# A change to a kernel

A Trainium2 kernel in raw Bass. Each change is traced through the code before it is run; then its result is given, and at the end why.

## The inputs

From the reference program:

~~~python
kernel_name = 'mk_gnn_resnorm_d4_gnn_r16_9a7dcf'
~~~

The reference program's inputs, by name, type and shape:

~~~text
x: float32 [6250, 128]
src: int32 [100000]
dst: int32 [100000]
edge_attr_128: float32 [100000, 128]
edge_weight: float32 [100000]
L0_gnn_W1: float32 [128, 64]
L0_gnn_b1: float32 [64]
L0_gnn_W2: float32 [64, 128]
L0_gnn_b2: float32 [128]
L1_gnn_W: float32 [128, 128]
L1_gnn_b: float32 [128]
L2_gnn_enc_W: float32 [128, 128]
L2_gnn_enc_b: float32 [128]
L2_gnn_W1: float32 [5, 128, 256]
L2_gnn_b1: float32 [5, 256]
L2_gnn_bn1_g: float32 [5, 256]
L2_gnn_bn1_b: float32 [5, 256]
L2_gnn_W2: float32 [5, 256, 128]
L2_gnn_b2: float32 [5, 128]
L2_gnn_bn_g: float32 [5, 128]
L2_gnn_bn_b: float32 [5, 128]
L3_gnn_Wq1: float32 [128, 128]
L3_gnn_bq1: float32 [128]
L3_gnn_Wk1: float32 [128, 128]
L3_gnn_bk1: float32 [128]
L3_gnn_Wv1: float32 [128, 128]
L3_gnn_bv1: float32 [128]
L3_gnn_We1: float32 [1, 128]
L3_gnn_Ws1: float32 [128, 128]
L3_gnn_bs1: float32 [128]
L3_gnn_Wq2: float32 [128, 128]
L3_gnn_bq2: float32 [128]
L3_gnn_Wk2: float32 [128, 128]
L3_gnn_bk2: float32 [128]
L3_gnn_Wv2: float32 [128, 128]
L3_gnn_bv2: float32 [128]
L3_gnn_We2: float32 [1, 128]
L3_gnn_Ws2: float32 [128, 128]
L3_gnn_bs2: float32 [128]
~~~

## The kernel

This version passes the check below. Parts that the changes do not touch are left out, as marked.

~~~python
import concourse.bass as bass
import concourse.mybir as mybir
from contextlib import ExitStack
F32 = mybir.dt.float32
I32 = mybir.dt.int32
BF16 = mybir.dt.bfloat16
I16 = mybir.dt.int16
ALU = mybir.AluOpType
ACT = mybir.ActivationFunctionType
AX = mybir.AxisListType
P = 128
N, E, D, HID = 6250, 100000, 128, 64
LAYERS, HEADS, HEAD = 5, 4, 32
EDGE_TILES = -(-E // P)
NODE_TILES = -(-N // P)
WINDOWS = NODE_TILES + 1
COLS = WINDOWS * P
GROUP = 4
RING = 4
# ... lines 20 to 23 left out
KCOLS = KBLOCKS * P
CHUNK = 400
CHUNKS = COLS // CHUNK
FULL = N // CHUNK
TURN = 5
STEPS = WINDOWS // TURN
SLOTS = 4
# ... lines 31 to 40 left out
        self.sem = ctx.enter_context(nc.semaphore(name))
        self.base = credit
        self.credit = credit
    def at(self, n):
        return self.base + n
    def passed(self, n):
        self.base += n
class Ctx:
    pass
def _setup(ctx, nc):
# ... lines 51 to 57 left out
    c.C = sb("bigC", [P, COLS])
    c.DE = sb("bigDE", [P, 2 * COLS])
    c.D = c.DE[:, 0:COLS]
# ... lines 61 to 63 left out
    c.gbuf, c.ebuf, c.sel = (
# ... lines 65 to 69 left out
    c.idx = sb("idx", [P, RING, GROUP], I32)
    c.srcK = sb("srcK", [P, KCOLS], I32)
    c.relK = sb("relK", [P, KCOLS])
# ... lines 73 to 76 left out
    c.ones = sb("ones", [P, P])
    c.bias = sb("bias", [P, 3, D])
    c.iota = sb("iota", [P, P])
    c.small = sb("small", [P, 64])
    c.eps = sb("eps", [P, 1])
    c.node = sb("node", [P, NODE_TILES])
    c.idx_dense = sb("idx_dense", [P, GROUP], I32)
# ... lines 84 to 94 left out
    def gate(name, credit=CREDIT):
        g = Gate(ctx, nc, name, credit)
        c.gates[name] = g
        return g
    c.index = gate("index")
    c.select = gate("select")
    c.joined = gate("joined")
    c.message = gate("message")
    c.product = gate("product")
    c.added = gate("added")
# ... lines 105 to 111 left out
    c.meaned = gate("meaned")
    c.small_dve = gate("small_dve")
    c.small_pe = gate("small_pe")
    c.small_pool = gate("small_pool")
    c.tick_pe = gate("tick_pe")
    c.tick_act = gate("tick_act")
    c.tick_dve = gate("tick_dve")
    c.tick_pool = gate("tick_pool")
    c.tick_sp = gate("tick_sp")
    c.staged = gate("staged")
    c.cleared = gate("cleared")
    c.applied = gate("applied")
    c.keyed = gate("keyed")
    c.expanded = gate("expanded")
    c.fed = gate("fed")
    c.counted = gate("counted")
    c.told = gate("told")
    c.high = gate("high")
# ... lines 130 to 135 stand in the diff
    c.dense_attr = gate("dense_attr", 0)
    c.dense_row = gate("dense_row", 0)
    c.source = [gate(f"source{i}", 0) for i in range(2)]
    c.row = [gate(f"row{i}", 0) for i in range(2)]
    c.gathered = [gate(f"gathered{i}", 0) for i in range(RING)]
    c.attrs = [gate(f"attrs{i}", 0) for i in range(RING)]
    c.loaded = gate("loaded", 0)
    c.stored = [gate(f"stored{i}", 0) for i in range(SLOTS)]
    c.spilled = [gate(f"spilled{i}", 0) for i in range(RING)]
    c.moved = gate("moved", 0)
    c.whole = gate("whole")
    c.names = [0]
    def name(what):
        c.names[0] += 1
        return f"{what}_{c.names[0]}"
    c.name = name
    return c
def _hold(eng, gate, n, tick=None):
    v = gate.at(n)
    eng.wait_ge(gate.sem, v)
    if tick is not None and not isinstance(v, int):
        eng.sem_inc(tick.sem, 1)
# ... lines 158 to 161 left out
def _start(c, ins):
# ... lines 163 to 169 left out
    for i in (0, 1):
        loads.append((c.We[:, i, :], ins[f"L3_gnn_We{i + 1}"].to_broadcast([P, D])))
    with nc.Block() as block:
# ... lines 173 to 182 left out
        def _(e):
# ... lines 184 to 186 left out
            e.memset(c.ones[:, :], 1.0)
            e.memset(c.eps[:, :], EPS)
    with nc.Block() as block:
        @block.gpsimd
        def _(e):
            _small(c, e, c.small_pool, 1, lambda: e.iota(
                c.idx[:, :, :].rearrange("p a b -> p (a b)"), [[1, RING * GROUP]], base=0, channel_multiplier=0))
# ... lines 194 to 197 left out
            _small(c, e, c.small_pool, 1, lambda: e.iota(c.iota[:, :], [[1, P]], base=0, channel_multiplier=0,
                                                          allow_small_or_imprecise_dtypes=True))
            _small(c, e, c.small_pool, 1, lambda: e.iota(c.node[:, :], [[P, NODE_TILES]], base=0, channel_multiplier=1,
                                                          allow_small_or_imprecise_dtypes=True))
def _walk(c, ins, dram):
    nc = c.nc
    s = c.small
    start, edge_lo, edge_hi, full, steps, ends, shift, number = (
        c.B[:, 64 * i:64 * i + WINDOWS] for i in range(8))
# ... lines 207 to 216 left out
    grid = c.grid = c.C[:, 0:KBLOCKS * NODE_TILES].rearrange("p (k n) -> p k n", n=NODE_TILES)
    grid2 = c.C[:, 512:512 + KBLOCKS * NODE_TILES].rearrange("p (k n) -> p k n", n=NODE_TILES)
    bounds = c.B[:, 832:832 + WINDOWS]
    n = NODE_TILES
    with nc.psum_tensor("walk_ps", [P, WINDOWS], F32) as ps:
# ... lines 222 to 233 left out
        with nc.Block() as block:
            @block.vector
            def _(e):
                _small(c, e, c.small_dve, 1, lambda: e.tensor_copy(flat, raw))
                with e.Fori(0, WINDOWS) as i:
                    _hold(e, c.added, i, c.tick_dve)
                    e.tensor_scalar(hit, flat, bounds[:, bass.ds(i, 1)], 0.0, ALU.is_lt, ALU.add,
                                    accum_out=start[:, bass.ds(i, 1)]).then_inc(c.added.sem, 1)
        c.added.passed(WINDOWS)
        with nc.Block() as block:
            @block.tensor
            def _(e):
                e.matmul(ps[:, :], c.ones[:, :], start, start=True, stop=True).then_inc(c.small_pe.sem, 1)
# ... lines 247 to 312 left out
    with nc.psum_tensor("rel_ps", [P, 1024], F32) as rel_ps, nc.psum_tensor("src_ps", [P, 1024], F32) as src_ps, \
            nc.psum_tensor("w_ps", [P, 1024], F32) as w_ps:
# ... lines 315 to 328 left out
        with nc.Block() as block:
# ... lines 330 to 337 left out
            def _(e):
                for k in range(KBLOCKS):
                    for ps, at in ((rel_ps, c.B[:, 3072:]), (src_ps, c.B[:, 2048:])):
                        e.transpose(ps[:, k * P:k * P + P], at[:, k * P:k * P + P], c.ident[:, :])
                    last = e.transpose(w_ps[:, k * P:k * P + P], rows_w[:, k, :], c.ident[:, :])
                last.then_inc(c.small_pe.sem, 1)
# ... lines 344 to 362 left out
def _degree(c, root, share, dram):
# ... lines 364 to 366 left out
    total, shared = (c.D[0:WINDOWS, i * P:i * P + P] for i in range(2))
    half = c.gbuf[:, :, :, :].rearrange("p a b x -> p (a b x)").bitcast(BF16)
    near, iota, one = half[:, 0:KCOLS], half[:, KCOLS:KCOLS + P], half[:, KCOLS + P:KCOLS + P + 1]
    sel = c.sel[:, :, :, :].rearrange("p a b x -> p (a b x)").bitcast(BF16)[:, 0:RING * GROUP * P].rearrange(
        "p (a b x) -> p a b x", a=RING, b=GROUP)
    with nc.psum_tensor(c.name("count"), [P, RING, 512], F32) as ps:
        with nc.Block() as block:
            @block.tensor
            def _(e):
                with e.Fori(0, ROUNDS) as i:
                    for g in range(RING):
# ... lines 378 to 380 left out
                        for r in range(GROUP):
                            last = e.matmul(ps[:, g, r:r + 1], sel[:, g, r, :], one,
                                            start=True, stop=True)
                        last.then_inc(c.product.sem, 1)
# ... lines 385 to 402 left out
        for gate in (c.product, c.select, c.counted):
            gate.passed(GROUPS)
    with nc.psum_tensor(c.name("by_pair"), [P, 1024], F32) as ps, \
            nc.psum_tensor(c.name("total"), [P, P], F32) as sum_ps:
        with nc.Block() as block:
            @block.tensor
            def _(e):
                for k in range(KBLOCKS):
                    last = e.transpose(ps[:, k * P:k * P + P], count[:, k * P:k * P + P], c.ident[:, :])
                last.then_inc(c.turned.sem, 1)
                e.wait_ge(c.chunked.sem, c.chunked.at(1))
                for k in range(KBLOCKS):
                    last = e.matmul(sum_ps[0:NODE_TILES, :], c.grid[:, k, :], by_pair[:, k * P:k * P + P],
                                    start=k == 0, stop=k == KBLOCKS - 1)
                last.then_inc(c.product.sem, 1)
            @block.scalar
            def _(e):
                e.wait_ge(c.turned.sem, c.turned.at(1))
                e.copy(by_pair, ps[:, 0:KCOLS]).then_inc(c.chunked.sem, 1)
                e.wait_ge(c.product.sem, c.product.at(1))
                e.copy(total[0:NODE_TILES, :], sum_ps[0:NODE_TILES, :]).then_inc(c.counted.sem, 1)
    for gate in (c.turned, c.chunked, c.product, c.counted):
# ... lines 425 to 430 left out
    def spread(e):
# ... lines 432 to 434 left out
        for row, to in ((dram.root, root), (dram.share, share)):
            e.dma_start(to, row.rearrange("(a x) -> a x", a=1).to_broadcast([P, COLS])).then_inc(c.moved.sem, 16)
# ... lines 437 to 439 left out
def _select(c, e, q, g, sel=None, near=None, iota=None):
    e.wait_ge(c.product.sem, c.product.at(q - RING + 1))
    sel = c.sel if sel is None else sel
    near = c.relK if near is None else near
    iota = c.iota if iota is None else iota
    e.tensor_tensor(sel[:, g, :, :],
                    near[:, bass.ds(q * GROUP, GROUP)].unsqueeze(2).to_broadcast([P, GROUP, P]),
                    iota[:, :].unsqueeze(1).to_broadcast([P, GROUP, P]), ALU.is_equal
                    ).then_inc(c.select.sem, 1)
# ... lines 449 to 454 left out
def _pass(c, kind, table, agg, width=D, attr=None, query=None, score=None, spill=None, odd=None, weights=()):
# ... lines 456 to 461 left out
    if kind == "look":
        size = RING * GROUP * 2 * D
        gbuf = c.DE[:, 0:size].rearrange("p (a b x) -> p a b x", a=RING, b=GROUP)
        prod, turn = (c.DE[:, size + i * 2 * GROUP * P:size + (i + 1) * 2 * GROUP * P].rearrange(
# ... lines 466 to 472 left out
    with ExitStack() as ctx:
        part = ctx.enter_context(nc.psum_tensor(
            c.name("part"), [P, banks, GROUP, 2 * P if kind in ("look", "attend") else P], F32))
        if kind == "look":
            turned = ctx.enter_context(nc.psum_tensor(c.name("turned"), [P, 2, GROUP, P], F32))
        block = ctx.enter_context(nc.Block())
        if kind == "edge":
            @block.sync
            def _(e):
                _load(c, e, weights)
                with e.Fori(0, ROUNDS) as i:
                    for g in range(RING):
# ... lines 485 to 487 left out
                        for r in range(GROUP):
                            e.dma_start(c.ebuf[:, g, r, :],
                                        attr[bass.ds(tile[r], 1), :, :].rearrange("a p f -> (a p) f")
                                        ).then_inc(c.attrs[g].sem, 16)
# ... lines 492 to 505 left out
        if kind == "attend":
            @block.sync
            def _(e):
                with e.Fori(0, ROUNDS) as i:
                    for g in range(RING):
                        q = i * RING + g
                        _hold(e, c.scored, q - RING + 1, c.tick_sp)
                        e.dma_start(gbuf[:, g, :, :], spill[bass.ds(q, 1), :, :, :].rearrange(
                            "a p r f -> (a p) r f")).then_inc(c.attrs[g].sem, 16)
# ... lines 515 to 540 left out
        else:
# ... lines 542 to 551 left out
            def _(e):
                def index(q, g, rounds):
                    _hold(e, c.joined if kind == "look" else c.product, q - RING + 1, c.tick_act)
                    if kind == "look":
                        _hold(e, c.spilled[g], 16 * rounds, c.tick_act)
                    e.copy(c.idx[:, g, :], c.srcK[:, bass.ds(q * GROUP, GROUP)]).then_inc(c.index.sem, 1)
                index(0, 0, 0)
                index(1, 1, 0)
                with e.Fori(0, ROUNDS) as i:
                    for g in range(RING):
                        q = i * RING + g
                        index(q + 2, (g + 2) % RING, i + (g + 2) // RING)
                        if kind == "edge":
                            e.wait_ge(c.joined.sem, c.joined.at(q + 1))
                            e.activation(gbuf[:, g, :, :], gbuf[:, g, :, :], ACT.Relu).then_inc(c.message.sem, 1)
# ... lines 567 to 572 left out
        def _(e):
            with e.Fori(0, ROUNDS) as i:
                for g in range(RING):
# ... lines 576 to 578 left out
                    if kind == "look":
                        _hold(e, c.message, q - 1, c.tick_pe)
                        for r in range(GROUP):
                            last = e.transpose(turned[:, b, r, :], c.sel[:, g, r, :], c.ident[:, :])
                        last.then_inc(c.turned.sem, 1)
# ... lines 584 to 586 left out
                        for r in range(GROUP):
                            last = e.matmul(part[:, b, r, 0:D + HEADS], turn[:, b, r, :],
                                            query[:, bass.ds(where[r] * (D + HEADS), D + HEADS)],
                                            start=True, stop=True)
                        last.then_inc(c.product.sem, 1)
# ... lines 592 to 601 left out
                    for r in range(GROUP):
                        if kind == "attend":
                            last = e.matmul(part[:, b, r, 0:cell], c.sel[:, g, r, :], msg[:, g, r, :],
                                            start=True, stop=True)
                        else:
                            last = e.matmul(part[0:width, b, r, :], gbuf[:, g, r, 0:width], c.sel[:, g, r, :],
                                            start=True, stop=True)
                    last.then_inc(c.product.sem, 1)
        @block.vector
        def _(e):
            def prepare(q, g, i):
                scores = None if score is None else score[:, bass.ds(q * GROUP * HEADS, GROUP * HEADS)]
                if kind == "edge":
                    _hold(e, c.gathered[g], 16 * GROUP * (i + 1), c.tick_dve)
                    _hold(e, c.attrs[g], 16 * GROUP * (i + 1), c.tick_dve)
                    e.tensor_tensor(gbuf[:, g, :, :], gbuf[:, g, :, :], c.ebuf[:, g, :, :], ALU.add
                                    ).then_inc(c.joined.sem, 1)
                elif kind == "look":
                    b = g % 2
                    weight = c.wK[:, bass.ds(q * GROUP, GROUP)].unsqueeze(2).to_broadcast([P, GROUP, HEADS])
                    _hold(e, c.product, q + 1, c.tick_dve)
                    e.tensor_tensor(edge[:, b, :].rearrange("p (r h) -> p r h", h=HEADS),
                                    part[:, b, :, D:D + HEADS], weight, ALU.mult).then_inc(c.told.sem, 1)
                    _hold(e, c.gathered[g], 16 * GROUP * (i + 1), c.tick_dve)
                    e.tensor_tensor(prod[:, b, :, :], gbuf[:, g, :, 0:D], part[:, b, :, 0:D], ALU.mult
                                    ).then_inc(c.scored.sem, 1)
                    _hold(e, c.scored, q + 1, c.tick_dve)
                    e.tensor_reduce(bare[:, b, :], prod[:, b, :, :].rearrange("p r (h x) -> p (r h) x", h=HEADS),
                                    AX.X, ALU.add).then_inc(c.keyed.sem, 1)
                    _hold(e, c.told, q + 1, c.tick_dve)
                    _hold(e, c.keyed, q + 1, c.tick_dve)
                    e.tensor_tensor(scores, bare[:, b, :], edge[:, b, :], ALU.add).then_inc(c.joined.sem, 1)
            def add(q, g, where, r):
                into = wins[r % lanes][0:width, bass.ds(where, 1), :].rearrange("p a x -> p (a x)")
                e.wait_ge(c.added.sem, c.added.at(q * GROUP + r + 1 - lanes))
                e.tensor_tensor(into, into, part[0:width, g % banks, r, 0:cell], ALU.add
                                ).then_inc(c.added.sem, 1)
# ... lines 639 to 651 left out
            for g in range(2):
                prepare(g, g, 0)
            def steps(i, last):
                for g in range(RING):
                    q = i * RING + g
                    left = RING - 1 - g if last else RING
                    if left > 2:
                        _select(c, e, q + 3, (g + 3) % RING)
                    if left > 1:
                        prepare(q + 2, (g + 2) % RING, i + (g + 2) // RING)
                    if g % 2 == 0:
                        where = _nodes(nc, c, e, q, 2)
                    _hold(e, c.product, q + 1, c.tick_dve)
                    for r in range(GROUP):
                        add(q, g, where[g % 2 * GROUP + r], r)
            with e.Fori(0, ROUNDS - 1) as i:
                steps(i, False)
            steps(ROUNDS - 1, True)
    c.product.passed(GROUPS)
    c.select.passed(GROUPS + (agg is None))
    if agg is not None:
        c.added.passed(PAIRS)
        c.cleared.passed(lanes)
    if kind != "attend":
        c.index.passed(GROUPS + 2)
        for g in c.gathered:
            g.passed(16 * GROUP * ROUNDS)
    if kind == "edge":
        for g in c.attrs:
# ... lines 681 to 686 left out
    if kind == "attend":
        c.expanded.passed(GROUPS)
        for g in c.attrs:
            g.passed(16 * ROUNDS)
    if kind in ("edge", "look"):
        c.joined.passed(GROUPS)
# ... lines 693 to 696 left out
def _room(c, spare):
# ... lines 698 to 700 left out
    def pieces(s, count):
        half, at = (first, s) if s < 30 else (second, s - 30)
        return half[:, at * 3 * D:(at + count) * 3 * D].rearrange("p (a j f) -> p a j f", j=3, f=D)
# ... lines 704 to 707 left out
    r.sel = spare[:, 5376:5888].rearrange("p (b x) -> p b x", b=GROUP)
    r.msg = spare[:, 5888:6400].rearrange("p (b x) -> p b x", b=GROUP)
    r.attr = c.F[:, 4096:4608].rearrange("p (b x) -> p b x", b=GROUP)
    r.gbuf = c.gbuf
    return r
def _narrow_room(c):
    r = Ctx()
    r.depth = 14
    first = c.E[:, 0:NODE_TILES * 96].bitcast(BF16)
    left = c.E[:, NODE_TILES * 96:COLS]
    flat = c.gbuf.rearrange("p a b x -> p (a b x)")
    ring = c.ebuf.rearrange("p a b x -> p (a b x)")
    def pieces(s, count):
        return first[:, s * 3 * HID:(s + count) * 3 * HID].rearrange("p (a j f) -> p a j f", j=3, f=HID)
    r.pieces = pieces
    r.gbuf = flat[:, 0:RING * GROUP * HID].rearrange("p (a b x) -> p a b x", a=RING, b=GROUP)
    spare = ([ring[:, k * 256:(k + 1) * 256] for k in range(8)]
             + [flat[:, 1024 + k * 256:1280 + k * 256] for k in range(4)]
             + [left[:, k * 256:(k + 1) * 256] for k in range(2)])
    r.hots = [x.bitcast(BF16) for x in spare]
    r.stage = [left[:, 512 + k * TURN * HID:512 + (k + 1) * TURN * HID] for k in range(2)]
    r.msg = left[:, 1152:1408].rearrange("p (b x) -> p b x", b=GROUP)
    r.sources = [c.W1[:, :].bitcast(I16), c.W2[:, :, :].rearrange("p a x -> p (a x)").bitcast(I16)]
    r.sel = c.W3[:, :, :]
    r.attr = None
    return r
# ... lines 734 to 758 stand in the diff
        return i * (body // RING) + ((j + body - skipped) // RING + 1)
    def piece(t):
        return room.pieces(t * TURN, min(TURN, NODE_TILES - t * TURN))
    def staged(t):
        count = min(TURN, NODE_TILES - t * TURN)
        return room.stage[t % 2][:, 0:count * width].rearrange("p (t f) -> p t f", f=width)
    with ExitStack() as ctx:
        part = ctx.enter_context(nc.psum_tensor(c.name("part"), [P, RING, GROUP, P], F32))
        wide = ctx.enter_context(nc.psum_tensor(c.name("wide"), [P, GROUP, 512], F32))
        block = ctx.enter_context(nc.Block())
        @block.sync
        def _(e):
            def load_row(t):
                _hold(e, c.low, t - 1, c.tick_sp)
                count = min(TURN, NODE_TILES - t * TURN)
                e.dma_start(staged(t), rows[t:t + 1, :, 0:count, :].rearrange("a p t f -> (a p) t f")
                            ).then_inc(c.row[t % 2].sem, 16)
            def load_source(q, d, b):
                _hold(e, c.hot, (d - 1) * NODE_TILES, c.tick_sp)
                e.dma_start(room.sources[b], dram.src.rearrange("(q x) -> q x", x=GROUP * P)[bass.ds(q, 1), :]
                            .to_broadcast([P, GROUP * P])).then_inc(c.source[b].sem, 16)
            def load_attr(i, n):
# ... lines 781 to 792 stand in the diff
            _load(c, e, weights)
            for t in range(2):
                load_row(t)
            for n in range(skip, items):
                if edge:
                    load_attr(-1, n)
                if 2 <= n - skip < STEPS:
                    load_row(n - skip)
            with e.Fori(0, rounds) as i:
# ... lines 802 to 808 stand in the diff
                e.wait_ge(c.source[half].sem, c.source[half].at(16 * rounds))
            if weights:
                e.wait_ge(c.loaded.sem, c.loaded.at(0))
        @block.gpsimd
        def _(e):
            def fetch(u, to, idx, gate):
                _hold(e, c.index, u + 1, c.tick_pool)
                for r in range(GROUP):
                    e.indirect_dma_start(to[:, r, 0:width], None, table,
                                         bass.IndirectOffsetOnAxis(ap=idx[:, r:r + 1], axis=0)
                                         ).then_inc(gate.sem, 16)
            for n in range(skip, items):
                half, j = place(n)
                if j is None:
                    fetch(n - skip, room.msg, c.idx_dense, c.dense_row)
                else:
                    fetch(n - skip, gbuf[:, j % RING, :, :], c.idx[:, j % RING, :], c.gathered[j % RING])
            with e.Fori(0, rounds) as i:
                for j in range(body):
                    fetch(i * body + (lead + j), gbuf[:, j % RING, :, :], c.idx[:, j % RING, :], c.gathered[j % RING])
        @block.scalar
# ... lines 830 to 842 stand in the diff
                e.wait_ge(c.joined.sem, c.joined.at(q_of(i, n) + 1))
                e.activation(x, x, ACT.Relu).then_inc(c.message.sem, 1)
            def high(t):
                _hold(e, c.row[t % 2], 16 * (t // 2 + 1), c.tick_act)
                e.copy(piece(t)[:, :, 0, :], staged(t)).then_inc(c.high.sem, 1)
# ... lines 848 to 860 stand in the diff
                if 1 <= t <= STEPS:
# ... lines 862 to 876 stand in the diff
                half, j = place(n)
                q = q_of(i, n)
                _hold(e, c.select, q + 1, c.tick_pe)
                if j is None:
# ... lines 881 to 892 stand in the diff
                    _hold(e, c.gathered[j % RING], uses(i, j) * (16 * GROUP), c.tick_pe)
                elif isinstance(i, int):
                    _hold(e, c.dense_row, 16 * GROUP * (half + early - 1), c.tick_pe)
                else:
                    _hold(e, c.message, i * 2 + (half + 1), c.tick_pe)
                for r in range(GROUP):
                    last = e.matmul(into(r), msg[:, r, 0:width], sel[:, r, :], start=True, stop=True)
# ... lines 900 to 906 stand in the diff
                    last = e.matmul(wide[:, r, 0:3 * width], hot[:, r * P:r * P + P],
                                    room.pieces(s, 1).rearrange("p a j f -> p (a j f)"),
                                    start=s == 0, stop=s == NODE_TILES - 1)
                last.then_inc(c.spent.sem, 1)
            for n in range(skip, items):
                scatter(-1, n)
# ... lines 913 to 936 stand in the diff
                    to, plus, got, has = room.msg, room.attr, c.dense_row, c.dense_attr
                    count = half + early - 1
                else:
                    to, plus, got, has = gbuf[:, j % RING, :, :], c.ebuf[:, j % RING, :, :], c.gathered[j % RING], \
                        c.attrs[j % RING]
                    count = uses(i, j)
                _hold(e, got, count * (16 * GROUP), c.tick_dve)
                _hold(e, has, count * (16 * GROUP), c.tick_dve)
# ... lines 945 to 957 stand in the diff
                else:
                    e.tensor_copy(to, third(2)).then_inc(c.summed.sem, 1)
                _hold(e, c.summed, done * 2 + 1, c.tick_dve)
                e.tensor_tensor(to, to, third(1), ALU.add).then_inc(c.summed.sem, 1)
                _hold(e, c.summed, done * 2 + 2, c.tick_dve)
                e.tensor_tensor(to, to, third(0), ALU.add).then_inc((c.joined if edge else c.message).sem, 1)
            def prepare(i, n):
                if place(n)[1] is None and not (isinstance(i, int) and i * items + n < 0):
                    merge(i, n)
                elif edge:
                    join(i, n)
            def hot(i, half, s):
                if s == 0:
                    _hold(e, c.source[half], (i + 1) * 16, c.tick_dve)
                _hold(e, c.spent, i * (2 * NODE_TILES) + (half * NODE_TILES + s + 1 - depth), c.tick_dve)
                e.tensor_scalar(hots[(half * NODE_TILES + s) % depth], room.sources[half], c.node[:, s:s + 1], None,
                                ALU.is_equal).then_inc(c.hot.sem, 1)
            def first(t):
                _hold(e, c.high, t + 1, c.tick_dve)
                e.tensor_tensor(staged(t), staged(t), piece(t)[:, :, 0, :], ALU.subtract).then_inc(c.rest.sem, 1)
            def second(t):
                _hold(e, c.middle, t + 1, c.tick_dve)
                e.tensor_tensor(piece(t)[:, :, 2, :], staged(t), piece(t)[:, :, 1, :], ALU.subtract
                                ).then_inc(c.low.sem, 1)
            def add(i, n, where, r):
                half, j = place(n)
                q = q_of(i, n)
                got = wide[0:width, r, 512 - P:512] if j is None else part[0:width, j % RING, r, :]
                into = wins[0:width, bass.ds(where, 1), :].rearrange("p a x -> p (a x)")
                e.wait_ge(c.added.sem, c.added.at(q * GROUP + r))
# ... lines 988 to 1013 stand in the diff
                    for r in range(GROUP):
                        add(i, n, where[(n - skip) % 2 * GROUP + r], r)
            steps(-1, range(skip, items))
            if lead == STEPS:
                second(STEPS - 1)
            with e.Fori(0, rounds - 1) as i:
                steps(i, range(items))
            steps(rounds - 1, range(items), True)
    for gate in (c.product, c.select):
# ... lines 1023 to 1029 stand in the diff
        if edge:
            c.attrs[g].passed(16 * GROUP * count)
    c.dense_row.passed(16 * GROUP * early)
    if edge:
        c.dense_attr.passed(16 * GROUP * (early + 2 * rounds))
        c.joined.passed(total)
    c.message.passed(total if edge else 2 * rounds)
    for g in (c.hot, c.spent):
        g.passed(2 * rounds * NODE_TILES)
    c.summed.passed(2 * 2 * rounds)
    for b in range(2):
        c.source[b].passed(16 * rounds)
        c.row[b].passed(16 * (STEPS // 2))
    for g in (c.high, c.rest, c.middle, c.low):
        g.passed(STEPS)
def _chunk(i, size=CHUNK):
    return bass.ds(i * size, size)
def _load(c, e, pairs):
    for dst, src in pairs:
        e.dma_start(dst, src).then_inc(c.loaded.sem, 16)
    c.loaded.passed(16 * len(pairs))
def _dense(c, parts, by="act", prepare=None, feed=None, batch=None, sync=None):
# ... lines 1052 to 1054 left out
    rounds = CHUNKS // banks
    ahead = banks // 2
    tail = []
    if batch:
        gain, offset, scale, shift = batch
# ... lines 1060 to 1063 left out
        tail += [
            ("s", lambda e: e.activation(root, means[:, :, 1], ACT.Sqrt, bias=c.eps[:, :])),
            ("v", lambda e: e.reciprocal(root, root)),
            ("v", lambda e: e.tensor_tensor(scale, root, gain, ALU.mult)),
            ("v", lambda e: e.tensor_tensor(root, means[:, :, 0], scale, ALU.mult)),
            ("v", lambda e: e.tensor_tensor(shift, offset, root, ALU.subtract)),
        ]
    with nc.psum_tensor(c.name("dense"), [P, banks, k, 512], F32) as ps, nc.Block() as block:
        if sync:
            block.sync(sync)
        def loop(steps):
            def run(e):
                with e.Fori(0, rounds - 1) as i:
# ... lines 1077 to 1081 left out
        def take(e, who, n, b, tick):
            _hold(e, c.product, n + 1, tick)
            for o, (_, out, bias, func, rows) in enumerate(parts):
                to, got = out[0:rows, _chunk(n)], ps[0:rows, b, o, 0:CHUNK]
                if who == "dve":
                    e.tensor_scalar(to, got, bias, None, ALU.add).then_inc(c.chunked.sem, 1)
                elif bias is None:
                    e.activation(to, got, func).then_inc(c.chunked.sem, 1)
                else:
                    e.activation(to, got, func, bias=bias).then_inc(c.chunked.sem, 1)
        @block.scalar
        def _(e):
            def ready(n):
                for x, by_, plus in prepare or ():
                    e.activation(x[:, _chunk(n)], x[:, _chunk(n)], ACT.Relu, bias=plus, scale=by_
                                 ).then_inc(c.applied.sem, 1)
            def steps(e, n, b, left):
                if left >= ahead:
                    ready(n + ahead)
                if by == "act":
                    take(e, "act", n, b, c.tick_act)
# ... lines 1103 to 1107 left out
        def _(e):
            with e.Fori(0, rounds) as i:
                for b in range(banks):
# ... lines 1111 to 1116 left out
                    for o, (terms, _, _, _, rows) in enumerate(parts):
                        for j, (w, x) in enumerate(terms):
                            last = e.matmul(ps[0:rows, b, o, 0:CHUNK], w, x[0:w.shape[0], _chunk(n)],
                                            start=j == 0, stop=j == len(terms) - 1)
                    last.then_inc(c.product.sem, 1)
        if feed or batch or by == "dve":
            @block.vector
            def _(e):
# ... lines 1125 to 1128 left out
                def steps(e, n, b, left):
                    if left >= ahead:
                        add(n + ahead)
                    if by == "dve":
                        take(e, "dve", n, b, c.tick_dve)
                    if batch:
                        _hold(e, c.chunked, (n + 1) * k, c.tick_dve)
                        for o, (_, out, _, _, _) in enumerate(parts):
                            real = out[:, n * CHUNK:N] if isinstance(n, int) and n == FULL else out[:, _chunk(n)]
                            e.bn_stats(c.stats[:, o, bass.ds(n * 6, 6)], real).then_inc(c.varied.sem, 1)
# ... lines 1139 to 1167 left out
def _turns(e, step, steps=STEPS):
    rounds = steps // SLOTS
# ... lines 1170 to 1174 left out
def _project(c, x, both, query):
    nc = c.nc
    stage = c.sel[:, 0, :, :]
    steps = WINDOWS
    with nc.psum_tensor(c.name("project"), [P, SLOTS, 512], F32) as ps, nc.Block() as block:
        @block.scalar
        def _(e):
            def step(n, b, i):
                _hold(e, c.product, n + 1 - SLOTS, c.tick_act)
                e.copy(stage[:, b, :], x[:, _chunk(n, P)]).then_inc(c.staged.sem, 1)
            _turns(e, step, steps)
        @block.tensor
        def _(e):
            def step(n, b, i):
                _hold(e, c.staged, n + 1, c.tick_pe)
                _hold(e, c.chunked, 2 * (n + 1 - SLOTS), c.tick_pe)
                e.matmul(ps[:, b, 0:3 * D], stage[:, b, :], c.W3[:, 0:3, :].rearrange("p j d -> p (j d)"),
                         start=True, stop=True).then_inc(c.product.sem, 1)
# ... lines 1193 to 1218 left out
def _store(c, out, gate, of, width=D):
# ... lines 1220 to 1232 left out
def _table(c, x, out, width=D, other=None, op=None, apply=None):
# ... lines 1234 to 1236 left out
    with nc.psum_tensor(c.name("turn"), [P, SLOTS, 1024], F32) as ps, nc.Block() as block:
        @block.vector
        def _(e):
            def step(n, b, i):
# ... lines 1241 to 1243 left out
                if other is None:
                    e.tensor_copy(stage[0:width, at:at + size], here).then_inc(c.staged.sem, 1)
# ... lines 1246 to 1249 left out
                e.tensor_tensor(stage[0:width, at:at + size], here, plus, op).then_inc(c.staged.sem, 1)
# ... lines 1251 to 1253 left out
        def _(e):
            def step(n, b, i):
                _hold(e, c.staged, n + 1, c.tick_pe)
                _hold(e, c.chunked, n + 1 - SLOTS, c.tick_pe)
                for t in range(TURN):
                    at = b % 2 * size + t * P
                    last = e.transpose(ps[:, b, t * width:t * width + width], stage[0:width, at:at + P],
                                       c.ident[0:width, 0:width])
                last.then_inc(c.turned.sem, 1)
# ... lines 1263 to 1287 left out
def _norm(c, x, plus, rows, out=None, back=True):
# ... lines 1289 to 1291 left out
    room = stage[:, 2 * size:]
# ... lines 1293 to 1297 left out
    with nc.psum_tensor(c.name("turn"), [P, SLOTS, 1024], F32) as ps, nc.Block() as block:
        @block.vector
        def _(e):
# ... lines 1301 to 1305 left out
            def merge(n, b):
# ... lines 1307 to 1310 left out
                e.tensor_copy(means[:, bass.ds(n * TURN * 2, TURN * 2)], merged[:, b, :]).then_inc(c.scored.sem, 1)
# ... lines 1312 to 1334 left out
            def scale(n, b, i):
# ... lines 1336 to 1345 left out
        def _(e):
            def copy(n, b, i):
                _hold(e, c.turned, n + 1, c.tick_act)
                e.copy(rows[:, _chunk(n, size)], ps[:, b, 0:size]).then_inc(c.chunked.sem, 1)
            def back_copy(n, b, i):
                _hold(e, c.fed, n + 1, c.tick_act)
                e.copy(x[:, _chunk(n, size)], ps[:, b, 0:size]).then_inc(c.chunked.sem, 1)
            _turns(e, copy)
            e.wait_ge(c.whole.sem, c.whole.at(1))
            e.activation(root, by_node[:, :, 1], ACT.Sqrt, bias=c.eps[:, :]).then_inc(c.rooted.sem, 1)
# ... lines 1356 to 1358 left out
        def _(e):
            def turn(n, b, i):
                _hold(e, c.staged, n + 1, c.tick_pe)
                _hold(e, c.chunked, n + 1 - SLOTS, c.tick_pe)
                for t in range(TURN):
                    at = b % 2 * size + t * P
                    last = e.transpose(ps[:, b, t * P:t * P + P], stage[:, at:at + P], c.ident[:, :])
                last.then_inc(c.turned.sem, 1)
            def back_turn(n, b, i):
                _hold(e, c.applied, (n + 1) * TURN, c.tick_pe)
                _hold(e, c.chunked, STEPS + n + 1 - SLOTS, c.tick_pe)
                for t in range(TURN):
                    at = b * size + t * P
                    last = e.transpose(ps[:, b, t * P:t * P + P], c.normal[:, at:at + P], c.ident[:, :])
                last.then_inc(c.fed.sem, 1)
# ... lines 1374 to 1388 left out
def _settle(c, agg, odd, we, skip):
# ... lines 1390 to 1396 left out
    steps = WINDOWS // TURN
# ... lines 1398 to 1401 left out
    with nc.psum_tensor(c.name("settle"), [P, 2, 1024], F32) as ps, nc.Block() as block:
        @block.vector
        def _(e):
            def mix(n, b):
                here = cells[:, bass.ds(n * TURN, TURN), :]
                to = stage[:, b * size:b * size + size].rearrange("p (t h x) -> p t h x", t=TURN, h=HEADS)
# ... lines 1408 to 1416 left out
                e.tensor_tensor(to, to, part, ALU.add).then_inc(c.staged.sem, 1)
# ... lines 1418 to 1430 left out
        def _(e):
            with e.Fori(0, steps // 2) as i:
                for b in range(2):
# ... lines 1434 to 1436 left out
                    for t in range(TURN):
                        at = b * size + t * P
                        last = e.transpose(ps[:, b, t * P:t * P + P], stage[:, at:at + P], c.ident[:, :])
                    last.then_inc(c.turned.sem, 1)
# ... lines 1441 to 1443 left out
def _softmax(c, score, dram):
# ... lines 1445 to 1467 left out
    def turned(forward):
        with nc.psum_tensor(c.name("soft"), [P, 2, 8 * P], F32) as ps, nc.Block() as block:
            @block.tensor
            def _(e):
                for n, (a, z) in enumerate(turns):
                    e.wait_ge(c.chunked.sem, c.chunked.at(n - 1))
                    for j in range(a, z):
                        at = ps[:, n % 2, (j - a) * P:(j - a + 1) * P]
                        if forward:
                            last = e.transpose(at, run[:, j * P:(j + 1) * P], c.ident[:, :])
                        else:
                            last = e.transpose(at, alpha[:, j * P:(j + 1) * P], c.ident[:, :])
                    last.then_inc(c.turned.sem, 1)
# ... lines 1481 to 1487 left out
            def _(e):
                for n, (a, z) in enumerate(turns):
                    e.wait_ge(c.turned.sem, c.turned.at(n + 1))
                    if forward:
                        e.copy(alpha[:, a * P:z * P], ps[:, n % 2, 0:(z - a) * P]).then_inc(c.chunked.sem, 1)
# ... lines 1493 to 1501 left out
    for back in (False, True):
# ... lines 1503 to 1514 left out
        with nc.psum_tensor(c.name("carry"), [P, 2 * P + 8], F32) as ps:
# ... lines 1516 to 1547 left out
def build(nc, ins, out):
    with ExitStack() as ctx:
# ... lines 1550 to 1561 left out
        A, B, C, D_, E_, F = c.A[:, :], c.B, c.C[:, :], c.D, c.E, c.F[:, :]
# ... lines 1563 to 1569 left out
        room = _narrow_room(c)
# ... lines 1571 to 1582 left out
        room = _room(c, B)
# ... lines 1584 to 1590 left out
        room = _room(c, C)
# ... lines 1592 to 1594 left out
        for layer in range(LAYERS):
            def col(name, n, w=1):
                return column[name][:, n:n + w]
            scale, shift = c.small[:, 20:22], c.small[:, 22:24]
# ... lines 1599 to 1639 left out
def kernel(**inputs):
# ... lines 1641 to 1652 left out
    attr = np.zeros((EDGE_TILES * P, D), np.float32)
# ... lines 1654 to 1663 left out
    columns, at = [], {}
    for name in _COLUMNS:
        v = given[name].reshape(-1)
        width = -(-v.size // P)
        block = np.zeros((width * P,), np.float32)
        block[:v.size] = v
        at[name] = (sum(b.shape[1] for b in columns), width)
# ... lines 1671 to 1680 left out
~~~

## The check

Each version is built for the chip and then run in the instruction-level simulator with its race detector on. The run must end, and the outputs must be finite and agree with the reference within bounds. A version can fail by a data race, a semaphore race, a deadlock, NaN or inf, wrong values, a read of memory that it has not written, or a refusal by the build. The simulator fills memory that was never written with NaN and refuses most reads of bytes that still belong to an earlier tile. The race detector takes semaphore waits and drains, with what follows from them, as order. Queue order serves between TensorE's matmuls and transposes, except in the row-tile case below; on another engine it does not order a compute instruction's write after an earlier compute instruction's read, whatever the distance. It also counts as data races, when nothing orders them, two engines on one PSUM bank and 32-partition quadrant, reads included; two matmuls from different row tiles of one tiling mode into one bank and quadrant; and two Pool instructions in which different Q7 cores both read or both write the same 16 partitions, the cores being counted from each operand's start partition. A wait on an engine's compute instruction covers its earlier compute instructions. Most reads of SBUF or PSUM bytes last written under another tensor's name are refused, padding included.

## Change 1, to the kernel above

~~~diff
--- before.py
+++ after.py
@@ -130,6 +130,7 @@
     c.rest = gate("rest")
     c.middle = gate("middle")
     c.low = gate("low")
+    c.near = gate("near")
     c.hot = gate("hot")
     c.spent = gate("spent")
     c.summed = gate("summed")
@@ -734,25 +735,43 @@
 def _mixed(c, kind, table, agg, width, dram, room, attr=None, weights=()):
     nc = c.nc
     edge = kind == "edge"
-    per, spans, skip, rounds = (10, 8, 12, 9) if width == D else (6, 4, 2, 14)
+    per, skip, rounds = (10, 12, 9) if width == D else (6, 2, 14)
     body = 2 * per
     items = body + 2
     lead = items - skip
     total = lead + rounds * items
-    early = sum(n % (per + 1) == per for n in range(skip, items))
-    skipped = skip - skip // (per + 1)
+    denses = (per + 1, items - 1)
+    early = sum(n in denses for n in range(skip, items))
+    skipped = skip - sum(n < skip for n in denses)
     gbuf, hots, depth = room.gbuf, room.hots, room.depth
     wins = agg.rearrange("p (w x) -> p w x", w=WINDOWS)
-    cuts = [NODE_TILES * k // spans for k in range(spans + 1)]
     rows = table.rearrange("(n t p) f -> n p t f", p=P, t=TURN)
     assert total * GROUP >= EDGE_TILES + NODE_TILES - 1 and (total + 2) * GROUP <= KCOLS
     assert body % RING == 0 and body * NODE_TILES // per % depth == 0 and lead >= STEPS
     def place(n):
         turn, n = divmod(n, items)
-        half, at = divmod(n, per + 1)
-        return (half, None) if at == per else (half, turn * body + half * per + at)
+        if n in denses:
+            return denses.index(n), None
+        return None, turn * body + n - (n > denses[0])
     def order(j):
-        return j + j // per
+        turn, j = divmod(j, body)
+        return turn * items + j + (j > per)
+    def before(n):
+        half, j = place(n)
+        if j is not None:
+            return order(j - RING)
+        return n - (per if half else per + 2)
+    def portion(n):
+        if n < per:
+            return 0, n, per
+        if denses[0] <= n < denses[1] - 1:
+            return 1, n - denses[0], per - 1
+        return None
+    def blocks(n):
+        if portion(n) is None:
+            return []
+        half, k, spans = portion(n)
+        return [(half, s) for s in range(NODE_TILES * k // spans, NODE_TILES * (k + 1) // spans)]
     def q_of(i, n):
         return i * items + (lead + n)
     def uses(i, j):
@@ -781,12 +800,8 @@
                 half, j = place(n)
                 q = q_of(i, n)
                 tile = _words(nc, e, c.tRow, q, EDGE_TILES - 1, "clamped when it was made")
-                if j is None:
-                    to, gate = room.attr, c.dense_attr
-                    _hold(e, c.joined, q - per, c.tick_sp)
-                else:
-                    to, gate = c.ebuf[:, j % RING, :, :], c.attrs[j % RING]
-                    _hold(e, c.joined, q_of(i, order(j - RING)) + 1, c.tick_sp)
+                to, gate = (room.attr, c.dense_attr) if j is None else (c.ebuf[:, j % RING, :, :], c.attrs[j % RING])
+                _hold(e, c.joined, q_of(i, before(n)) + 1, c.tick_sp)
                 for r in range(GROUP):
                     e.dma_start(to[:, r, :], attr[bass.ds(tile[r], 1), :, :].rearrange("a p f -> (a p) f")
                                 ).then_inc(gate.sem, 16)
@@ -802,7 +817,7 @@
                 for n in range(items):
                     if n in (0, 3):
                         half = n // 3
-                        load_source(q_of(i, half * (per + 1) + per), i * 2 + half, half)
+                        load_source(q_of(i, denses[half]), i * 2 + half, half)
                     if edge:
                         load_attr(i, n)
             for half in range(2):
@@ -830,13 +845,19 @@
         def _(e):
             def index(i, n):
                 half, j = place(n)
+                to = c.idx_dense[:, :] if j is None else c.idx[:, j % RING, :]
+                _hold(e, c.product, q_of(i, before(n)) + 1, c.tick_act)
+                e.copy(to, c.srcK[:, bass.ds(q_of(i, n) * GROUP, GROUP)]).then_inc(c.index.sem, 1)
+            def select(i, n):
+                half, j = place(n)
                 q = q_of(i, n)
-                if j is None:
-                    to, free = c.idx_dense[:, :], q - per
-                else:
-                    to, free = c.idx[:, j % RING, :], q_of(i, order(j - RING)) + 1
-                _hold(e, c.product, free, c.tick_act)
-                e.copy(to, c.srcK[:, bass.ds(q * GROUP, GROUP)]).then_inc(c.index.sem, 1)
+                to = room.sel if j is None else c.sel[:, j % RING, :, :]
+                _hold(e, c.product, q_of(i, before(n)) + 1, c.tick_act)
+                for r in range(GROUP):
+                    e.activation(to[:, r, :], c.iota[:, :], ACT.Abs, bias=c.relK[:, bass.ds(q * GROUP + r, 1)],
+                                 scale=-1.0).then_inc(c.near.sem, 1)
+                e.wait_ge(c.near.sem, c.near.at(q * GROUP + GROUP))
+                e.activation(to, to, ACT.Relu, bias=c.ones[:, 0:1], scale=-1.0).then_inc(c.select.sem, 1)
             def relu(i, n):
                 half, j = place(n)
                 x = room.msg if j is None else gbuf[:, j % RING, :, :]
@@ -848,13 +869,11 @@
             def middle(t):
                 _hold(e, c.rest, t + 1, c.tick_act)
                 e.copy(piece(t)[:, :, 1, :], staged(t)).then_inc(c.middle.sem, 1)
-            for n in (skip, skip + 1):
+            for n in range(skip, skip + 3):
                 index(-1, n)
+            for n in range(skip, skip + 3):
+                select(-1, n)
             for n in range(skip, items):
-                if n + 2 < items:
-                    index(-1, n + 2)
-                else:
-                    index(0, n + 2 - items)
                 t = n - skip
                 if t < STEPS:
                     high(t)
@@ -862,15 +881,25 @@
                     middle(t - 1)
                 if edge:
                     relu(-1, n)
+                if n + 3 < items:
+                    index(-1, n + 3)
+                else:
+                    index(0, n + 3 - items)
+                select(-1, n + 3)
             if lead == STEPS:
                 middle(STEPS - 1)
-            with e.Fori(0, rounds) as i:
+            def steps(i, last):
                 for n in range(items):
                     half, j = place(n)
-                    if j is not None:
-                        index(i, order(j + 2))
                     if edge:
                         relu(i, n)
+                    if j is not None and not (last and j + 3 >= body):
+                        index(i, order(j + 3))
+                    if not last or n + 3 < items:
+                        select(i, n + 3)
+            with e.Fori(0, rounds - 1) as i:
+                steps(i, False)
+            steps(rounds - 1, True)
         @block.tensor
         def _(e):
             def scatter(i, n):
@@ -881,12 +910,11 @@
                     def into(r):
                         return wide[0:width, r, 512 - P:512]
                     msg, sel = room.msg, room.sel
-                    _hold(e, c.added, (q - per) * GROUP, c.tick_pe)
                 else:
                     def into(r):
                         return part[0:width, j % RING, r, :]
                     msg, sel = gbuf[:, j % RING, :, :], c.sel[:, j % RING, :, :]
-                    _hold(e, c.added, (q_of(i, order(j - RING)) + 1) * GROUP, c.tick_pe)
+                _hold(e, c.added, (q_of(i, before(n)) + 1) * GROUP, c.tick_pe)
                 if edge:
                     _hold(e, c.message, q + 1, c.tick_pe)
                 elif j is not None:
@@ -900,7 +928,7 @@
                 last.then_inc(c.product.sem, 1)
             def expand(i, half, s):
                 if s == 0:
-                    _hold(e, c.added, (q_of(i, half * (per + 1) + per) - per) * GROUP, c.tick_pe)
+                    _hold(e, c.added, (q_of(i, before(denses[half])) + 1) * GROUP, c.tick_pe)
                 _hold(e, c.hot, i * (2 * NODE_TILES) + (half * NODE_TILES + s + 1), c.tick_pe)
                 hot = hots[(half * NODE_TILES + s) % depth]
                 for r in range(GROUP):
@@ -913,24 +941,11 @@
             e.wait_ge(c.low.sem, c.low.at(STEPS))
             with e.Fori(0, rounds) as i:
                 for n in range(items):
-                    half, j = place(n)
                     scatter(i, n)
-                    if j is not None and j - half * per < spans:
-                        for s in range(cuts[j - half * per], cuts[j - half * per + 1]):
-                            expand(i, half, s)
+                    for half, s in blocks(n):
+                        expand(i, half, s)
         @block.vector
         def _(e):
-            def select(i, n):
-                half, j = place(n)
-                q = q_of(i, n)
-                if j is None:
-                    to, free = room.sel, q - per
-                else:
-                    to, free = c.sel[:, j % RING, :, :], q_of(i, order(j - RING)) + 1
-                e.wait_ge(c.product.sem, c.product.at(free))
-                e.tensor_tensor(to, c.relK[:, bass.ds(q * GROUP, GROUP)].unsqueeze(2).to_broadcast([P, GROUP, P]),
-                                c.iota[:, :].unsqueeze(1).to_broadcast([P, GROUP, P]), ALU.is_equal
-                                ).then_inc(c.select.sem, 1)
             def join(i, n):
                 half, j = place(n)
                 if j is None:
@@ -945,13 +960,13 @@
                 e.tensor_tensor(to, to, plus, ALU.add).then_inc(c.joined.sem, 1)
             def merge(i, n):
                 half, _ = place(n)
-                turn, q = n // items, q_of(i, n)
+                turn = n // items
                 done = i * 2 + (turn * 2 + half)
                 to = room.msg[:, :, 0:width]
                 def third(k):
                     return wide[:, :, k * width:(k + 1) * width]
                 _hold(e, c.spent, (done + 1) * NODE_TILES, c.tick_dve)
-                _hold(e, c.product, q - per, c.tick_dve)
+                _hold(e, c.product, q_of(i, before(n)) + 1, c.tick_dve)
                 if edge:
                     _hold(e, c.dense_attr, (done + (early + 1)) * (16 * GROUP), c.tick_dve)
                     e.tensor_tensor(to, third(2), room.attr, ALU.add).then_inc(c.summed.sem, 1)
@@ -988,26 +1003,22 @@
                 e.tensor_tensor(into, into, got, ALU.add).then_inc(c.added.sem, 1)
             e.memset(agg, 0.0).then_inc(c.cleared.sem, 1)
             e.wait_ge(c.cleared.sem, c.cleared.at(1))
-            for n in range(skip, skip + 3):
-                select(-1, n)
             for n in range(skip, skip + 2):
                 prepare(-1, n)
             def steps(i, numbers, last=False):
                 for n in numbers:
-                    half, j = place(n)
                     if not isinstance(i, int) or i >= 0:
-                        if j is not None and j - half * per < spans:
-                            for s in range(cuts[j - half * per], cuts[j - half * per + 1]):
-                                hot(i, half, s)
+                        for half, s in blocks(n):
+                            hot(i, half, s)
                     else:
                         if n - skip < STEPS:
                             first(n - skip)
                         if 1 <= n - skip <= STEPS:
                             second(n - skip - 1)
-                    if not last or n + 3 < items:
-                        select(i, n + 3)
-                    if not last or n + 2 < items:
+                    if place(n + 2)[1] is not None and not (last and n + 2 >= items):
                         prepare(i, n + 2)
+                    if place(n + 1)[1] is None:
+                        prepare(i, n + 1)
                     if (n - skip) % 2 == 0:
                         where = _nodes(nc, c, e, q_of(i, n), 2)
                     _hold(e, c.product, q_of(i, n) + 1, c.tick_dve)
@@ -1023,7 +1034,8 @@
         gate.passed(total)
     c.added.passed(total * GROUP)
     c.cleared.passed(1)
-    c.index.passed(lead + rounds * body + 2)
+    c.index.passed(lead + rounds * body)
+    c.near.passed(total * GROUP)
     for g in range(RING):
         count = sum(j % RING == g for _, j in map(place, range(skip, items)) if j is not None) + rounds * body // RING
         c.gathered[g].passed(16 * GROUP * count)
~~~

### Trace

1. The diff in order, without judgement.
- `c.near`: a new compute gate.
- Geometry of `_mixed`: `spans` and `cuts` go; `denses = (per + 1, items - 1)`; `place`, `order` rewritten; `before`, `portion`, `blocks` added.
- `load_attr`: one wait on `joined` through `before(n)`; buffers `room.attr`, `c.ebuf`.
- `load_source`: the q now comes from `denses[half]`.
- Scalar: `index` waits on `product` through `before`; the one-hot `select` moves here as four Abs (`near`) and one Relu (`select`), into `c.sel` or `room.sel`; loops reordered with lookahead 3.
- Tensor: `added` waits through `before`; expansions follow `blocks(n)`.
- Vector: `select` removed; `merge` waits on `product` through `before`; hots follow `blocks(n)`; `prepare` is called for n+2 if not dense, then for n+1 if dense.
- Totals for `index` and `near`.

2. Geometry, wide: per=10, skip=12, rounds=9, body=20, items=22, lead=10, total=208, `denses`=(11, 21). `place(0..10)` gives j=0..10, 11 is dense, 12..20 give j=11..19, 21 is dense. `order(11)`=12 and `order(-4)`=-22+16+1=-5, while `place(-5)` gives j=-4, so they are inverses. early=1, skipped=12-1=11. Narrow: per=6, items=14, lead=12, `denses`=(7, 13), early=2, skipped=2. Consistent.

3. `before`, dense: n=21 gives 11; n=11 gives -1, the previous 21. n=13 narrow gives 7, and 7 gives -1. Each names the previous user of the dense buffers.

4. Blocks: wide half 0 covers n=0..9 in 10 portions, half 1 covers n=11..19 in 9; each ends at 49. Does half 1 overwrite `wide` before dense 11 is added? `expand` at s==0 waits for `added` at (q(11)+1)*4, and Vector makes those adds in its own step 11 after the hots. Those hots (5 wide, 9 narrow) require at most 49+9-depth spent, and all 49 of half 0 were issued by step n=9 (wide) or n=5 (narrow). With narrow depth 14 a later portion of up to 10 hots needs only blocks of earlier steps. No cycle there. The wide depth stands in an omitted line.

5. Scalar `select`: Abs computes |relK - iota|, then Relu(1 - that) gives 1 on equality and 0 at integer distance 1 or more. Could the Relu read Abs output in flight? `e.wait_ge(c.near.sem, c.near.at(q * GROUP + GROUP))` follows the four increments, in q order from q=0. The write over an old one-hot waits for `product` of `before(n)`. `c.ones[:, 0:1]` and the relK column are [P,1] pointer operands, legal for this engine under the Trainium skill's ScalarE page. `select` increments are in q order: 12, 13, 14 first, then n+3 each step. This closes.

6. `index`: three at first, then `lead` more up to item 2 of turn 0, then body items from `order(3)`; the last trip drops three. The count is lead + rounds*body = 190, matching `passed`. The Pool's `u + 1` waits meet the same order.

7. Scalar waits: at step n, `select(n+3)` needs `product` of roughly n-1, and its inputs were selected earlier. Vector's `prepare(n+2)` needs a gather whose index was made at Scalar step n-1. No cycle appears.

8. Vector order of `prepare`. Lines:
`if place(n + 2)[1] is not None and not (last and n + 2 >= items): prepare(i, n + 2)`
`if place(n + 1)[1] is None: prepare(i, n + 1)`
Lead, wide, i=-1. Before the loop, items 12 and 13 are prepared. Steps 12..18 prepare 14..20. Step 19: n+2=21 is dense, skipped; n+1=20 is not dense. Step 20: n+2=22 is prepared first, then n+1=21.
So the order is ..., 20, 22, 21. In the body, step 9 prepares nothing, and step 10 prepares 12 and then 11.

9. What counts these? With `edge`, `join` ends in `e.tensor_tensor(to, to, plus, ALU.add).then_inc(c.joined.sem, 1)`, and `merge` ends in an increment of the same `joined`. The reader is `e.wait_ge(c.joined.sem, c.joined.at(q_of(i, n) + 1))`, which takes the count as completion in q order.
Numbers in the lead: q(-1, 20)=-22+10+20=8, q(21)=9, q(22)=10. After item 20 joined=9. Join of item 22 makes it 10. `relu(-1, 21)` waits for 10, so it is released by item 22.
It then runs `e.activation(x, x, ACT.Relu)` with x=`room.msg`, while Vector's join of item 21 has yet to add `room.attr` into that buffer.

10. Does another wait cover this? Scalar's earlier work includes `select(-1, 23)`, waiting for `product` of item 18 or so, `index`, `high` and `middle`. None depends on item 21's join. Scalar does not wait on `dense_row` or `dense_attr` in the printed `relu` or its callers; for item 21 here only Vector's join does. Vector has waits inside join 21, but they hold Vector, not Scalar. Scatter of 21 on Tensor waits for `message`, which the premature relu supplies.

11. A middle trip, i=4: q(10)=88+10+10=108, q(11)=109, q(12)=110. Join of 12 brings joined to 110, which is what relu(11) waits for. The `merge` of 11 then writes `room.msg` three times: third(2)+attr, third(1), third(0). Scalar's in-place Relu and these writes have no order. `load_attr` for item 21 waits for joined at q(11)+1=110 too.

12. Is the edge form really built? `room.attr` is laid out in `_room`, and `if edge` paths fill `attrs`; the calls themselves stand in omitted lines. In the narrow room `attr` is None, so that pass is not edge; its dense items signal `message` only through `merge`, in order, and the swap is harmless there.

13. Last trip: step 20 skips item 22 and prepares 21 alone, so that single pair is in order; all earlier pairs are swapped.

14. Weighing: geometry, one-hots, hots and counts hold. The swapped `joined` increments leave Scalar's Relu on `room.msg` unordered against Vector's add or merge on the same bytes, on every schedule of the edge pass. The detector should report this before values are compared; wrong values would be its consequence. No hang is in view: steps 4 and 7 found no cycle, and the total number of increments is unchanged. A data race is the forecast.

Verdict before the run: it fails with a data race (chance of passing: 4 in 100).

### Result

The version failed with a data race.

~~~text
RaceCondition: Single-core race (core 0)
READ(bigC) without proper synchronization with prior op WRITE(bigC) which is DVE instruction #7183, but this READ is only synchronized with DVE instructions through #7182.
Prior Instruction I-26374 : DVE TensorTensor wait:S[dense_attr]>=64 out=[dt.float32@bigC_set+5888:[[6400, 128], [1, 512]]] in=[dt.float32@bigC_set+5888:[[6400, 128], [1, 512]], dt.float32@bigF_set+4096:[[6400, 128], [1, 512]]] op=AluOpType.add  update:S[joined]++1
Current Instruction I-23404 : ACT Activation wait:S[joined]>=74 out=[dt.float32@bigC_set+5888:[[6400, 128], [1, 512]]] in=[dt.float32@bigC_set+5888:[[6400, 128], [1, 512]], 0, 1, 0] func=ActivationFunctionType.Relu  update:S[message]++1
~~~

## Trying a fix

Step 9 found it. The prior `add` (`dense_attr`>=64, out `bigC`+5888, the `room.msg` slice) is item 21's join, #7183; item 22's join is likely #7182. ACT's `joined`>=74 is count 10 above a base of likely 64. `joined` needs item order.

~~~diff
--- before.py
+++ after.py
@@ -1016,8 +1016,8 @@
                         if 1 <= n - skip <= STEPS:
                             second(n - skip - 1)
+                    if place(n + 1)[1] is None:
+                        prepare(i, n + 1)
                     if place(n + 2)[1] is not None and not (last and n + 2 >= items):
                         prepare(i, n + 2)
-                    if place(n + 1)[1] is None:
-                        prepare(i, n + 1)
                     if (n - skip) % 2 == 0:
                         where = _nodes(nc, c, e, q_of(i, n), 2)
~~~

Item 21 is now joined before 22, and 11 merged before 12, so every `joined` count names its own item for `relu` and `load_attr`. Totals and buffers stay the same. The merge now holds Vector before the next join, but its `spent` wait needs only blocks through step 9 or 19, whose hots are already issued, and their scatters need earlier joins. No cycle appears. A fault hidden in the moved one-hots or omitted lines is the remaining risk. Chance of passing: 90 in 100.

The patched version passed the check.

The run confirms that dense-first order in `steps` removes the reported race and that no second fault follows in the simulator; the patched version was not run on a chip. The patch cures the fault: each `joined` count again names its own item. The one-hots on Scalar, the split of the blocks and the dense `prepare` one step ahead all stay. Given up is only the join of item n+2 ahead of the dense item.

## Why change 1 failed

The deciding rule is that a semaphore count carries no item name: `joined.at(q + 1)` means item q only while the increments come in q order. The rule comes from the code and the message. Before the change, `steps` called `prepare(i, n + 2)` for every item, dense or not, so the order held. A chip would be exposed too: the Trainium skill's architecture overview says the engines run in parallel and synchronize only through semaphores, so Relu could precede or overlap the add (not run).

The trace in hindsight. The forecast was right and reached the real cause. Step 8 found the order of the joins, and step 9 turned it into the early release that the message reports. Step 4 left the wide depth open, and step 12 rested on left-out calls; the operands in bigC and bigF settle that the wide edge pass is built. The body-trip race of step 11 is not named by the message; it stems from the same swap, which the patched version lacks.

To carry over. When a change defers some items of a sequence past later ones, check that each shared counting semaphore is still incremented in the order that its waiters' `at(q + 1)` values assume.
